# A change to a kernel

A Trainium2 kernel in raw Bass. Each change is traced through the code before it is run; then its result is given, and at the end why.

## The inputs

From the reference program:

~~~python
kernel_name = 'mk_decoder_preln_d2_seqx_r8_51af06'
~~~

The reference program's inputs, by name, type and shape:

~~~text
x: float32 [32, 128, 128]
ctx_1024: float32 [32, 128, 128]
itok_S_0_31: int32 [128]
L0_attn_W_DQ: float32 [64, 8]
L0_attn_W_UQ: float32 [8, 64]
L0_attn_W_DKV: float32 [128, 8]
L0_attn_W_UKV: float32 [16, 128]
L0_attn_W_QR: float32 [64, 8]
L0_attn_W_KR: float32 [64, 8]
L0_attn_W_O: float32 [8, 8]
L0_attn_q_norm_w: float32 [8]
L0_attn_k_norm_w: float32 [8]
L0_xattn_Wq: float32 [128, 128]
L0_xattn_Wkv: float32 [128, 16]
L0_xattn_Wc: float32 [128, 128]
L0_ffn_wf: float32 [128, 128]
L0_ffn_uf: float32 [128, 128]
L0_ffn_bf: float32 [128]
L0_ffn_wi: float32 [128, 128]
L0_ffn_ui: float32 [128, 128]
L0_ffn_bi: float32 [128]
L0_ffn_wc: float32 [128, 128]
L0_ffn_uc: float32 [128, 128]
L0_ffn_bc: float32 [128]
L0_ffn_wo: float32 [128, 128]
L0_ffn_uo: float32 [128, 128]
L0_ffn_bo: float32 [128]
L0_ffn_in_c: float32 [128]
L1_attn_Wq: float32 [128, 128]
L1_attn_bq: float32 [128]
L1_attn_Wk: float32 [128, 128]
L1_attn_bk: float32 [128]
L1_attn_Wv: float32 [128, 128]
L1_attn_bv: float32 [128]
L1_attn_Wp: float32 [128, 128]
L1_attn_bp: float32 [128]
L1_attn_Wo: float32 [128, 128]
L1_attn_bo: float32 [128]
L1_attn_u: float32 [1, 16, 1, 8]
L1_attn_v: float32 [1, 16, 1, 8]
L1_ffn_w_gate: float32 [16, 128]
L1_ffn_w1_e: float32 [16, 64, 128]
L1_ffn_w3_e: float32 [16, 64, 128]
L1_ffn_w2_e: float32 [16, 128, 64]
L1_ffn_w1_s: float32 [128, 128]
L1_ffn_w3_s: float32 [128, 128]
L1_ffn_w2_s: float32 [128, 128]
~~~

## The kernel

This version passes the check below. Parts that the changes do not touch are left out, as marked.

~~~python
from contextlib import ExitStack
import concourse.bass as bass
from concourse import mybir
F32 = mybir.dt.float32
BF16 = mybir.dt.bfloat16
I32 = mybir.dt.int32
ALU = mybir.AluOpType
ACT = mybir.ActivationFunctionType
AX = mybir.AxisListType
NB, S, D = 32, 128, 128
H, HD = 16, 8
R, PT = 4, 4
GW = 32
# ... lines 14 to 17 left out
STACK, USED = 64, 48
LEFT_SLOTS = ((0, 3, 1), (3, 2, 1), (5, 1, 1))
# ... lines 20 to 25 stand in the diff
EX, FW = 16, 64
TILES = EX * FW // 128 + 1
class Phase:
    pass
def wait(eng, sem, count):
    if isinstance(count, int) and count <= 0:
        return
    eng.wait_ge(sem, count)
def at(i, n=1):
    return bass.ds(i, n)
MANY = 99
def body_pairs(eng, body, tail=1):
    body(0, 0, NB - 1)
    body(1, 1, NB - 2)
    with eng.Fori(1, NB // 2 - tail) as pair:
        b = pair * 2
        body(b, 0, MANY)
# ... lines 43 to 48 stand in the diff
    body(1, 1, groups - 2)
    with eng.Fori(1, groups // 2 - 1) as pair:
        g = pair * 2
        body(g, 0, MANY)
        body(g + 1, 1, MANY)
    body(groups - 2, 0, 1)
    body(groups - 1, 1, 0)
def decoder(nc, t, out):
    with ExitStack() as ctx:
        def sb(name, shape, dt=F32):
            return ctx.enter_context(nc.sbuf_tensor(name, shape, dt))
        def sems(prefix, names):
            return [ctx.enter_context(nc.semaphore(f"{prefix}_{n}")) for n in names.split()]
        X = sb("X", [S, NB, D])
        consts = sb("consts", [128, C_END])
        ident = consts[:, C_ID:C_ID + 128]
        identb = sb("identb", [128, 128], BF16)
        causal4 = sb("causal4", [128, PT, 128], BF16)
        psum = ctx.enter_context(nc.psum_tensor("psum", [128, 8, 512], F32))
        bank = [psum[:, i, :] for i in range(8)]
# ... lines 69 to 76 left out
        xnT = sb("xnT", [D, S])
        squares = sb("squares", [S, 2 * H, HD])
# ... lines 79 to 84 stand in the diff
        kT = sb("kT", [128, 2, H // 2, S], BF16)
        values = sb("values", [S, 2, H, GW])
        outT = sb("outT", [128, R, S])
        negmax = sb("negmax", [S, 2, PT])
        probs = sb("probs", [S, 2, PT, S])
        probsT = sb("probsT", [S, 2, PT, S])
        recip = sb("recip", [S, H])
        attn = sb("attn", [S, 1, H, HD])
# ... lines 93 to 106 left out
        attnT = sb("attnT", [H * HD, S])
        stacks = sb("stacks", [S, 3, H, STACK], BF16)
        staged = sb("staged", [S, 3, H, HD])
        rest = sb("rest", [S, H, HD])
        v_stage = sb("v_stage", [S, 2, H, HD])
        KEYS = 192
        ctxT = sb("ctxT", [D, NB, S])
        w_qx = sb("w_qx", [D, D])
# ... lines 115 to 128 stand in the diff
        cell0 = sb("cell0", [D, 1])
        half_bias = sb("half_bias", [D, 2])
# ... lines 131 to 134 left out
        seqT = sb("seqT", [D, NB, S])
# ... lines 136 to 146 left out
        summed = sb("summed", [S, 2, PT, S])
# ... lines 148 to 152 left out
        xn4 = sb("xn4", [S, 4, D])
        itok = sb("itok", [1, S], I32)
# ... lines 155 to 160 stand in the diff
        w_down = sb("w_down", [128, TILES, D])
        spread = yT[0:3 * EX, 0:TILES - 1, :]
        spreadb = sb("spreadb", [3 * EX, TILES - 1, 128], BF16)
        xT = summed[:, :, :, :]
        scores4 = sb("scores4", [S, 4, EX])
        top = sb("top", [S, 4, 4, 2, 2])
# ... lines 167 to 188 left out
        k0 = Phase()
# ... lines 190 to 192 left out
        [A.proj, A.sq, A.ms, A.mse, A.rr, A.qn, A.qtop, A.kn1, A.kn2, A.kn, A.ktop, A.split, A.vst, A.v,
         A.qT_ps, A.qT, A.kT_ps, A.kT, A.s, A.mx, A.p, A.pT_ps, A.pT, A.o, A.oT, A.oT_ps, A.rec, A.on, A.x] = sems(
            "a", "proj sq ms mse rr qn qtop kn1 kn2 kn ktop split vst v qT_ps qT kT_ps kT s mx p pT_ps pT o "
            "oT oT_ps rec on x")
        norm = sems("norm", "stats aggr var rstd xn xnT_ps xnT")
        def share_norm(q, base):
            q.base = base
            q.stats, q.aggr, q.var, q.rstd, q.xn, q.xnT_ps, q.xnT = norm
        share_norm(A, 0)
        A.summed, A.mixed, A.out_free, A.attn_free = A.s, A.p, A.on, A.x
        A.scores, A.prob_bank, A.out_bank = quads[0:2], bank[2:4], bank[4]
# ... lines 204 to 218 stand in the diff
        share_norm(C, 2 * NB)
        C.ln_bank = bank[2]
        STEP_GROUPS = NB // 4
        C.gate_bank = bank[0:2]
        C.h_bank, C.hT_bank = bank[4:6], bank[6:8]
        P = Phase()
        [P.proj, P.q2, P.q, P.k, P.split, P.vst, P.v, P.bias, P.q2T_ps, P.q2T, P.qT_ps, P.qT, P.kT_ps, P.kT,
         P.e, P.es, P.s, P.add, P.mx, P.p, P.pT_ps, P.pT, P.o, P.oT, P.oT_ps, P.rec, P.on, P.aT_ps, P.aT,
         P.y, P.x, P.bqs, P.zeroed, P.pos, P.skewed, P.placed] = sems(
# ... lines 228 to 230 left out
        def operand_slots(which):
            return RIGHT_SLOTS if which == K else LEFT_SLOTS
        def splits(n, which=0):
            return SPLIT_STEPS * (3 * n + which + 1)
        P.summed, P.mixed, P.out_free, P.attn_free = P.add, P.p, P.x, P.aT_ps
        P.score_bank = quads[0:2]
# ... lines 237 to 242 stand in the diff
        share_norm(E, 3 * NB + NB // 4)
        E.ln_bank = bank[5]
        E.y_bank, E.turn_bank = bank[0:2], bank[2:4]
# ... lines 246 to 292 left out
        F.combine_bank, F.y_bank, F.ln_bank, F.gate_bank = bank[4], bank[5], bank[6], bank[7]
# ... lines 294 to 300 left out
        def ln_stats(dve, q, b, prev):
# ... lines 302 to 312 left out
        def turn_xn(pe, q, n, free, free_count):
            wait(pe, q.xn, q.base + n + 1)
            wait(pe, free, free_count)
            pe.transpose(q.ln_bank[:, 0:S], xn[:, 0, :], ident).then_inc(q.xnT_ps, 1)
        def save_xnT(act, q, n, dst, free, free_count):
            wait(act, q.xnT_ps, q.base + n + 1)
            wait(act, free, free_count)
            act.activation(dst, q.ln_bank[:, 0:S], ACT.Copy).then_inc(q.xnT, 1)
        def split_heads(pool, which, slots, sem, count, begin):
            src, stack = staged[:, which, :, :], stacks[:, which, :, :].rearrange("s h (t d) -> s h t d", d=HD)
            def part(i):
                first, n, step = slots[i]
# ... lines 325 to 337 left out
        def part_slots(which, slots, i):
            first, n, step = slots[i]
            return stacks[:, which, :, :].rearrange("s h (t d) -> s h t d", d=HD)[:, :, first:first + (n - 1) * step + 1:step, :]
        def first_part(act, which, slots, src, sem):
            n = slots[0][1]
            act.activation(part_slots(which, slots, 0), src.unsqueeze(2).broadcast_to([S, H, n, HD]), ACT.Copy).then_inc(sem, 1)
        def other_parts(dve, which, slots, sem, count):
            wait(dve, sem, count)
            dve.tensor_tensor(rest[:, :, :], staged[:, which, :, :], part_slots(which, slots, 0)[:, :, 0, :], ALU.subtract).then_inc(sem, 1)
            wait(dve, sem, count + 1)
            n = slots[1][1]
            dve.tensor_copy(part_slots(which, slots, 1), rest[:, :, :].unsqueeze(2).broadcast_to([S, H, n, HD])).then_inc(sem, 1)
            wait(dve, sem, count + 2)
            dve.tensor_tensor(part_slots(which, slots, 2)[:, :, 0, :], rest[:, :, :], part_slots(which, slots, 1)[:, :, 0, :],
                              ALU.subtract).then_inc(sem, 1)
        def turn_stack(pe, q, which, sem):
            turned = q.head_bank.bitcast(BF16).rearrange("k (t s) -> k t s", s=S)
            for t in range(H // 2):
                last = pe.transpose(turned[:, t, :], stacks[:, which, 2 * t:2 * t + 2, :].rearrange("s h k -> s (h k)"), identb[:, :])
            last.then_inc(sem, 1)
        def save_stack(act, q, ps, sem, dst, n, free=None, free_count=0):
            wait(act, ps, n + 1)
            if free is not None:
                wait(act, free, free_count)
# ... lines 362 to 384 stand in the diff
            wait(pool, q.xn, q.base + n)
            pool.tensor_tensor(out=rstd[:, :], in0=vareps[:, :], in1=minus_half[:, 0:1], op=ALU.pow).then_inc(q.rstd, 1)
        def ln_apply(dve, q, b, n):
            wait(dve, q.rstd, q.base + n + 1)
            wait(dve, q.xnT_ps, q.base + n)
            dve.tensor_scalar(xn[:, :, :], X[:, at(b), :], meanvar[:, 0:1], rstd[:, 0:1],
                              ALU.subtract, ALU.mult).then_inc(q.xn, 1)
        def row_max(dve, q, n, r):
            wait(dve, q.summed, n * R + r + 1)
            wait(dve, q.p, n * R + r - 1)
            scores = q.scores[r % 2]
# ... lines 396 to 400 left out
        def exps(act, q, n, r):
            wait(act, q.mx, n * R + r + 1)
            wait(act, q.pT_ps, n * R + r - 1)
            for p in range(PT):
                last = act.activation(probs[:, r % 2, p, :], q.scores[r % 2][:, p, :], ACT.Exp,
                                      bias=negmax[:, r % 2, p:p + 1], scale=1.0)
            last.then_inc(q.p, 1)
        def turn_probs(pe, q, n, r):
            wait(pe, q.mixed, n * R + r + 1)
            wait(pe, q.pT, n * R + r - 1)
            for p in range(PT):
                last = pe.transpose(q.prob_bank[r % 2][:, p * S:(p + 1) * S], q.probs[:, r % 2, p, :], ident)
            last.then_inc(q.pT_ps, 1)
        def save_probsT(dve, q, n, r):
            wait(dve, q.pT_ps, n * R + r + 1)
            wait(dve, q.o, n * R + r - 1)
            dve.tensor_copy(probsT[:, r % 2, :, :].rearrange("s p k -> s (p k)"), q.prob_bank[r % 2]).then_inc(q.pT, 1)
        def weigh_values(pe, q, n, par, r):
# ... lines 419 to 427 left out
        def save_outT(act, q, n):
            wait(act, q.o, (n + 1) * R)
            wait(act, q.oT_ps, n)
            act.activation(outT[:, :, :].rearrange("k r s -> k (r s)"), q.out_bank, ACT.Copy).then_inc(q.oT, 1)
# ... lines 432 to 436 left out
        def normalise(dve, q, n, denominators=None):
            turned = q.out_bank.rearrange("s (h k) -> s h k", h=H)
# ... lines 439 to 461 left out
        def _(sp):
# ... lines 463 to 518 left out
            for g in range(NG):
                sp.wait_ge(F.x, g + 1)
                sp.dma_start(out[4 * g:4 * g + 4].rearrange("b s d -> s b d"), X[:, 4 * g:4 * g + 4, :]).then_inc(done.out, 16)
            sp.wait_ge(done.out, 16 * NG)
        @block.gpsimd
        def _(pool):
            pool.dma_start(X[:, :, :], t["x"].rearrange("b s d -> s b d")).then_inc(ld.x, 16)
            pool.memset(stacks[:, :, :, :], 0.0).then_inc(k0.zero, 1)
            pool.memset(values[:, :, :, :], 0.0).then_inc(k0.ones, 1)
            pool.wait_ge(k0.ones, 1)
# ... lines 529 to 535 stand in the diff
                wait(pool, A.mse, n + 1)
# ... lines 537 to 540 left out
            def residual(n):
                wait(pool, A.on, n + 1)
                pool.tensor_tensor(out=X[:, at(n), :], in0=X[:, at(n), :],
                                   in1=attn[:, :, :, :].rearrange("s a h d -> s a (h d)"), op=ALU.add).then_inc(A.x, 1)
            def place_v(n, par):
                wait(pool, A.vst, n + 1)
                wait(pool, A.o, (n - 1) * R)
                pool.sem_inc(k0.carry, 1)
# ... lines 549 to 559 left out
            for n in range(3):
                ln_rstd(pool, A, n)
# ... lines 562 to 564 left out
                    place_v(0, 0)
# ... lines 566 to 594 stand in the diff
                ln_group_rstd(pool, C, 0)
                with pool.Fori(1, STEP_GROUPS) as g:
                    ln_group_rstd(pool, C, g)
            recurrence()
            def relative_attention():
                def place_v(n, par):
                    wait(pool, P.vst, n + 1)
                    wait(pool, P.o, (n - 1) * R)
                    pool.tensor_tensor(out=values[:, par, :, 0:HD], in0=v_stage[:, par, :, :],
                                       in1=bias_rows[:, 4, :].rearrange("s (h d) -> s h d", h=H), op=ALU.add).then_inc(P.v, 1)
# ... lines 605 to 608 left out
                def split(n, which):
# ... lines 610 to 671 left out
        def _(dve):
# ... lines 673 to 705 left out
            def query_parts(n):
                wait(dve, A.qtop, n + 1)
                other_parts(dve, QUERY, LEFT_SLOTS, A.split, 6 * n)
# ... lines 709 to 766 left out
            row_max(dve, A, 0, 0)
# ... lines 768 to 828 stand in the diff
                def cell(s):
                    wait(dve, C.f, s + 1)
                    dve.scalar_tensor_tensor(out=keep[:, :], in0=gates[:, 0, :], scalar=1.0, in1=cell2[:, :],
                                             op0=ALU.add, op1=ALU.mult).then_inc(C.keep, 1)
                    wait(dve, C.c, s + 1)
                    dve.scalar_tensor_tensor(out=fresh[:, :], in0=gates[:, 1, :], scalar=1.0, in1=gates[:, 2, :],
                                             op0=ALU.add, op1=ALU.mult).then_inc(C.fresh, 1)
                    wait(dve, C.fresh, s + 1)
                    dve.scalar_tensor_tensor(out=cell2[:, :], in0=keep[:, :], scalar=0.5, in1=fresh[:, :],
                                             op0=ALU.mult, op1=ALU.add).then_inc(C.cell, 1)
                dve.wait_ge(ld.g, LOADS_C)
                dve.tensor_scalar(uc[:, :, :], uc[:, :, :], 0.5, None, ALU.mult).then_inc(C.scaled, 1)
                dve.tensor_scalar(half_bias[:, :], gate_bias[:, 0:2], 0.5, None, ALU.mult).then_inc(C.scaled, 1)
# ... lines 842 to 874 left out
            def relative_attention():
                proj = P.ln_bank[:, 128:512].rearrange("s (w h d) -> s w h d", w=3, h=H)
                def rows(i):
# ... lines 878 to 1088 left out
        def _(act):
# ... lines 1090 to 1128 left out
            for n in range(3):
# ... lines 1130 to 1134 left out
                if n == 0:
                    top_key(0)
                    save_stack(act, A, A.qT_ps, A.qT, qT[:, 0, :, :], 0)
                    save_stack(act, A, A.kT_ps, A.kT, kT[:, 0, :, :], 0)
            exps(act, A, 0, 0)
# ... lines 1140 to 1202 stand in the diff
            def recurrence():
                def activate(s, par):
                    wait(act, C.g, s + 1)
                    bank_g = C.gate_bank[par].rearrange("m (g s) -> m g s", g=4)
                    act.activation(gates[:, 0, :], bank_g[:, 0, :], ACT.Tanh, bias=half_bias[:, 0:1], scale=0.5).then_inc(C.f, 1)
                    act.activation(gates[:, 1, :], bank_g[:, 1, :], ACT.Tanh, bias=half_bias[:, 1:2], scale=0.5)
                    act.activation(gates[:, 2, :], bank_g[:, 2, :], ACT.Tanh, bias=gate_bias[:, 2:3], scale=1.0).then_inc(C.c, 1)
                act.wait_ge(B.x, NB)
                act.wait_ge(C.scaled, 2)
                def save_group(g):
                    wait(act, C.xnT_ps, C.base + g + 1)
                    act.activation(seqT[:, at(4 * g, 4), :], C.ln_bank.rearrange("d (b s) -> d b s", b=4), ACT.Copy).then_inc(C.xnT, 1)
                def body(g, left):
                    for k in range(4):
                        activate(4 * g + k, k % 2)
                        if left >= 2 and k == 2:
                            save_group(g + 2)
# ... lines 1220 to 1225 left out
                def squash(g, par):
                    wait(act, C.z, g + 1)
                    wait(act, C.hT_ps, g - 1)
                    act.activation(hidden[:, par, :, :].rearrange("o b s -> o (b s)"), C.h_bank[par], ACT.Tanh,
                                   bias=gate_bias[:, 3:4], scale=1.0).then_inc(C.h, 1)
# ... lines 1231 to 1364 left out
        def _(pe):
# ... lines 1366 to 1376 left out
            def project(n):
                wait(pe, A.xnT, n + 1)
                wait(pe, A.kn, n)
                wait(pe, A.vst, n)
                pe.matmul(A.proj_bank, xnT[:, :], wblk[:, :, :, :].rearrange("e w h d -> e (w h d)"),
                          start=True, stop=True).then_inc(A.proj, 1)
            def score(n, par, r):
# ... lines 1384 to 1388 left out
                for p in range(PT):
                    last = pe.matmul(bank[r % 2][:, p * S:(p + 1) * S], rows_of(qT[:, par, :, :], r, p),
                                     rows_of(kT[:, par, :, :], r, p), start=False, stop=(p == PT - 1),
                                     skip_group_check=True)
                last.then_inc(A.s, 1)
            def turn_queries(n):
                wait(pe, A.split, 6 * n + 3)
                wait(pe, A.kT, n)
                turn_stack(pe, A, QUERY, A.qT_ps)
# ... lines 1398 to 1428 left out
            for n in range(3):
# ... lines 1430 to 1432 left out
                if n == 0:
                    turn_queries(0)
                    turn_keys(0)
            score(0, 0, 0)
            score(0, 0, 1)
            body_pairs(pe, body, tail=2)
            turn_out(pe, A, NB - 1)
# ... lines 1440 to 1506 stand in the diff
            cross_attention()
            def recurrence():
                def inputs(s, par):
                    wait(pe, C.c, s - 1)
                    for g in range(3):
                        pe.matmul(C.gate_bank[par][:, g * S:(g + 1) * S].unsqueeze(1), wx[:, g, :], seqT[:, at(s), :],
# ... lines 1513 to 1564 left out
            def relative_attention():
                def project(n):
                    wait(pe, P.xnT, P.base + n + 1)
                    pe.matmul(P.ln_bank[:, 128:512], xnT[:, :], wqkv[:, :, :].rearrange("e w d -> e (w d)"),
                              start=True, stop=True).then_inc(P.proj, 1)
# ... lines 1570 to 1585 left out
                def score(n, par, r):
                    if r == 0:
                        wait(pe, P.kT, n + 1)
                    wait(pe, P.add, n * R + r - 1)
                    for p in range(PT):
                        last = pe.matmul(P.score_bank[r % 2][:, p, :], rows_of(qT[:, par, :, :], r, p),
                                         rows_of(kT[:, par, :, :], r, p), start=True, stop=True)
                    last.then_inc(P.s, 1)
                def body(b, par, left):
                    later = not isinstance(b, int) or b > 0
# ... lines 1596 to 1799 left out
~~~

## The check

Each version is built for the chip and then run in the instruction-level simulator with its race detector on. The run must end, and the outputs must be finite and agree with the reference within bounds. A version can fail by a data race, a semaphore race, a deadlock, NaN or inf, wrong values, a read of memory that it has not written, or a refusal by the build. The simulator fills memory that was never written with NaN and refuses most reads of bytes that still belong to an earlier tile.

## Change 1, to the kernel above

~~~diff
--- before.py
+++ after.py
@@ -20,6 +20,7 @@
 RIGHT_SLOTS = ((1, 3, 2), (2, 2, 2), (0, 1, 1))
 SPLIT_STEPS = 4
 QUERY, KEY = 1, 2
+MAX_SLOT = 56
 C_ID, C_CAUSAL, C_HEAD, C_REP, C_SIN = 0, 128, 256, 272, 400
 C_TIE_G, C_TIE_E, C_PARTS = 528, 544, 800
 C_END = 802
@@ -43,6 +44,14 @@
         body(b + 1, 1, MANY)
     for b in range(NB - 2 * tail, NB):
         body(b, b % 2, NB - 1 - b)
+def body_quads(eng, body):
+    for b in range(4):
+        body(b, b, NB - 1 - b)
+    with eng.Fori(1, NB // 4 - 1) as quad:
+        for k in range(4):
+            body(quad * 4 + k, k, MANY)
+    for b in range(NB - 4, NB):
+        body(b, b % 4, NB - 1 - b)
 def group_pairs(eng, body):
     groups = NB // 4
     body(0, 0, groups - 1)
@@ -79,6 +88,7 @@
         ms = sb("ms", [S, 2 * H])
         ms_eps = sb("ms_eps", [S, 2 * H])
         rr = sb("rr", [S, 2 * H])
+        rowmax = sb("rowmax", [S, 2, H])
         kn1 = sb("kn1", [S, H, HD])
         kn2 = sb("kn2", [S, H, HD])
         qT = sb("qT", [128, 2, H // 2, S], BF16)
@@ -115,14 +125,13 @@
         w_kv = sb("w_kv", [D, 2 * HD])
         w_kvx = sb("w_kvx", [D, 2, STACK // HD, HD])
         w_cx = sb("w_cx", [D, D])
-        k3T = sb("k3T", [128, 2, KEYS])
+        BOTH = 128
+        one_rows = sb("one_rows", [128, 1])
+        k3T = sb("k3T", [128, 2, 2 * BOTH])
         key_top = sb("key_top", [128, KEYS], BF16)
         key_rest = sb("key_rest", [128, KEYS])
-        kstack = sb("kstack", [128, 2, KEYS], BF16)
-        kvT = sb("kvT", [128, S])
-        v8 = sb("v8", [S, 2, GW])
-        probs3 = sb("probs3", [S, 2, PT, KEYS])
-        denom = sb("denom", [S, 2, H])
+        kstack = sb("kstack", [128, 4, KEYS], BF16)
+        v8 = sb("v8", [S, 2, 2, GW])
         wx = sb("wx", [D, 4, D])
         uc = sb("uc", [D, 4, D])
         gate_bias = sb("gate_bias", [D, 4])
@@ -155,6 +164,7 @@
         gathered = pos_score[:, :, :, :]
         yT = sb("yT", [D, NB, S])
         y_stage = hidden[:, :, :, :]
+        shiftedT = seqT[:, 16:24, :].rearrange("k a s -> k (a s)").bitcast(BF16).rearrange("k (a t s) -> k a t s", a=2, t=H // 2)
         w_gate = sb("w_gate", [D, EX])
         w_up1 = sb("w_up1", [D, TILES, 128])
         w_up3 = sb("w_up3", [D, TILES, 128])
@@ -204,15 +214,17 @@
         A.ln_bank, A.proj_bank, A.head_bank = bank[5], bank[6], bank[7]
         A.probs, A.shared_v, A.stacked = probs, None, True
         B = Phase()
-        [B.proj, B.q, B.k, B.kv, B.ksum, B.split, B.ks, B.vT_ps, B.v, B.qT_ps, B.qT, B.s, B.mx, B.p, B.ab,
-         B.pT_ps, B.pT, B.o, B.oT, B.oT_ps, B.rec, B.on, B.aT_ps, B.aT, B.y, B.x] = sems(
-            "b", "proj q k kv ksum split ks vT_ps v qT_ps qT s mx p ab pT_ps pT o oT oT_ps rec on aT_ps aT y "
+        [B.proj, B.q, B.kv, B.split, B.ks, B.vT_ps, B.v, B.qT_ps, B.qT, B.s, B.mx, B.nm, B.again_ps, B.again,
+         B.s2, B.s2b, B.p, B.pb, B.o, B.oT, B.oT_ps, B.rec, B.on, B.aT_ps, B.aT, B.y, B.x] = sems(
+            "b", "proj q kv split ks vT_ps v qT_ps qT s mx nm again_ps again s2 s2b p pb o oT oT_ps rec on aT_ps aT y "
             "x")
         share_norm(B, NB)
-        B.summed, B.mixed, B.out_free, B.attn_free = B.s, B.ab, B.x, B.aT_ps
-        B.scores = [psum[:, 2 * i:2 * i + 2, 0:2 * KEYS].rearrange("s b (h k) -> s b h k", h=2) for i in range(2)]
-        B.prob_bank, B.out_bank, B.ln_bank, B.head_bank = bank[4:6], bank[6], bank[7], bank[7]
-        B.probs, B.shared_v, B.stacked = probs, v8, True
+        B.attn_free = B.aT_ps
+        B.max_space = psum[:, 0:2, 0:2 * KEYS].rearrange("s b (h k) -> s b h k", h=2)
+        B.attn_space, B.y_space = bank[0][:, 2 * KEYS:2 * KEYS + S], bank[1][:, 2 * KEYS:2 * KEYS + D]
+        B.score_bank, B.sum_bank, B.out_bank, B.ln_bank, B.head_bank = bank[2:4], bank[4], bank[5], bank[6], bank[7]
+        B.stacked = True
+        probs_sum = probs
         C = Phase()
         [C.g, C.f, C.c, C.keep, C.fresh, C.cell, C.zero_cell, C.scaled, C.z, C.h, C.hT_ps, C.x] = sems(
             "c", "g f c keep fresh cell zero_cell scaled z h hT_ps x")
@@ -237,6 +249,7 @@
         P.scores = [summed[:, i, :, :] for i in range(2)]
         P.prob_bank, P.out_bank, P.ln_bank, P.pos_bank, P.head_bank = bank[2:4], bank[4], bank[5], bank[6], bank[7]
         P.probs, P.shared_v, P.stacked = probs, None, True
+        P.attn_space, P.y_space = P.out_bank[:, 144:144 + S], P.out_bank[:, 272:272 + D]
         E = Phase()
         [E.by_pool, E.by_dve, E.by_act, E.mm, E.ev, E.st, E.turned, E.x] = sems(
             "e", "by_pool by_dve by_act mm ev st turned x")
@@ -362,23 +375,24 @@
             act.activation(dst.rearrange("k t s -> k (t s)"), q.head_bank.bitcast(BF16), ACT.Copy).then_inc(sem, 1)
         def head(r, p):
             return 8 * (r // 2) + 2 * p + r % 2
-        def rows_of(turned, r, p):
+        def rows_of(turned, r, p, used=USED):
             half = (r % 2) * STACK
-            return turned[half:half + USED, head(r, p) // 2, :]
+            return turned[half:half + used, head(r, p) // 2, :]
         def turn_attn(pe, q, n):
             wait(pe, q.on, n + 1)
             wait(pe, q.aT, n)
-            pe.transpose(q.out_bank[:, 144:144 + S], attn[:, 0, :, :].rearrange("s h d -> s (h d)"), ident).then_inc(q.aT_ps, 1)
+            pe.transpose(q.attn_space, attn[:, 0, :, :].rearrange("s h d -> s (h d)"), ident).then_inc(q.aT_ps, 1)
         def save_attnT(act, q, n):
             wait(act, q.aT_ps, n + 1)
             wait(act, q.y, n)
-            act.activation(attnT[:, :], q.out_bank[:, 144:144 + S], ACT.Copy).then_inc(q.aT, 1)
+            act.activation(attnT[:, :], q.attn_space, ACT.Copy).then_inc(q.aT, 1)
         def output(pe, q, n, weights):
             wait(pe, q.aT, n + 1)
-            pe.matmul(q.out_bank[:, 272:272 + D], attnT[:, :], weights, start=True, stop=True).then_inc(q.y, 1)
+            wait(pe, q.x, n)
+            pe.matmul(q.y_space, attnT[:, :], weights, start=True, stop=True).then_inc(q.y, 1)
         def residual_y(dve, q, n):
             wait(dve, q.y, n + 1)
-            dve.tensor_tensor(X[:, at(n), :], X[:, at(n), :], q.out_bank[:, 272:272 + D].unsqueeze(1), ALU.add)\
+            dve.tensor_tensor(X[:, at(n), :], X[:, at(n), :], q.y_space.unsqueeze(1), ALU.add)\
                .then_inc(q.x, 1)
         def ln_rstd(pool, q, n):
             wait(pool, q.var, q.base + n + 1)
@@ -529,7 +543,9 @@
             pool.memset(values[:, :, :, HD:HD + 1], 1.0).then_inc(k0.ones, 1)
             pool.memset(minus_half[:, :], -0.5).then_inc(k0.half, 1)
             pool.memset(w_kvx[:, :, :, :], 0.0).then_inc(k0.kvzero, 1)
-            pool.memset(v8[:, :, :], 0.0).then_inc(k0.kvzero, 1)
+            pool.memset(v8[:, :, :, :], 0.0).then_inc(k0.kvzero, 1)
+            pool.wait_ge(k0.kvzero, 2)
+            pool.memset(v8[:, :, :, HD:HD + 1], 1.0).then_inc(k0.kvzero, 1)
             pool.memset(pos_rows[:, :, :, 0:1], 0.0).then_inc(P.zeroed, 1)
             pool.wait_ge(k0.half, 1)
             def rms_rsqrt(n):
@@ -566,29 +582,45 @@
             body_pairs(pool, body, tail=2)
             residual(NB - 1)
             def cross_attention():
-                def key_sum(n, par):
-                    wait(pool, B.k, 2 * (n + 1))
-                    pool.tensor_tensor(out=k3T[:, par, 64:128], in0=k3T[:, par, 0:64], in1=k3T[:, par, 128:192],
-                                       op=ALU.add).then_inc(B.ksum, 1)
-                def mix(n, r):
-                    wait(pool, B.p, n * R + r + 1)
-                    wait(pool, B.pT_ps, n * R + r - 1)
-                    pool.tensor_tensor(out=probs[:, r % 2, :, :], in0=probs3[:, r % 2, :, 0:128],
-                                       in1=probs3[:, r % 2, :, 64:192], op=ALU.add).then_inc(B.ab, 1)
-                def body(b, par, left):
-                    mix(b, 0)
-                    if left >= 1:
-                        key_sum(b + 1, 1 - par)
-                    mix(b, 1)
-                    mix(b, 2)
-                    if left >= 2:
-                        ln_rstd(pool, B, b + 2)
-                    mix(b, 3)
+                def key_top_1(n, par):
+                    wait(pool, B.kv, n + 1)
+                    wait(pool, B.ks, 4 * n)
+                    pool.sem_inc(k0.carry, 1)
+                    pool.tensor_copy(key_top[:, :], k3T[:, par, 0:KEYS]).then_inc(B.ks, 1)
+                def key_top_2(n):
+                    wait(pool, B.ks, 4 * n + 2)
+                    pool.sem_inc(k0.carry, 1)
+                    pool.tensor_copy(key_top[:, :], key_rest[:, :]).then_inc(B.ks, 1)
+                def query_parts(n, par):
+                    wait(pool, B.q, 2 * n + 2)
+                    pool.sem_inc(k0.carry, 1)
+                    pool.tensor_tensor(out=rest[:, :, :], in0=staged[:, par, :, :], in1=part_slots(par, LEFT_SLOTS, 0)[:, :, 0, :],
+                                       op=ALU.subtract).then_inc(B.split, 1)
+                    wait(pool, B.split, 3 * n + 1)
+                    pool.sem_inc(k0.carry, 1)
+                    twice = LEFT_SLOTS[1][1]
+                    pool.tensor_copy(part_slots(par, LEFT_SLOTS, 1), rest[:, :, :].unsqueeze(2).broadcast_to([S, H, twice, HD]))\
+                        .then_inc(B.split, 1)
+                    wait(pool, B.split, 3 * n + 2)
+                    pool.tensor_tensor(out=part_slots(par, LEFT_SLOTS, 2)[:, :, 0, :], in0=rest[:, :, :],
+                                       in1=part_slots(par, LEFT_SLOTS, 1)[:, :, 0, :], op=ALU.subtract).then_inc(B.split, 1)
+                def body(b, four, left):
+                    par = four % 2
+                    if left >= 2:
+                        query_parts(b + 2, par)
+                        key_top_1(b + 2, par)
+                    if left >= 3:
+                        ln_rstd(pool, B, b + 3)
+                    if left >= 2:
+                        key_top_2(b + 2)
                 pool.wait_ge(A.x, NB)
-                ln_rstd(pool, B, 0)
-                key_sum(0, 0)
-                ln_rstd(pool, B, 1)
-                body_pairs(pool, body)
+                for n in range(2):
+                    ln_rstd(pool, B, n)
+                    query_parts(n, n)
+                    key_top_1(n, n)
+                    key_top_2(n)
+                ln_rstd(pool, B, 2)
+                body_quads(pool, body)
             cross_attention()
             def recurrence():
                 pool.wait_ge(B.x, NB)
@@ -768,61 +800,76 @@
             body_pairs(dve, body, tail=2)
             normalise(dve, A, NB - 1)
             def cross_attention():
-                def key_stack(n, par):
-                    keys = k3T[:, par, :]
-                    wait(dve, B.ksum, n + 1)
-                    wait(dve, B.ks, 4 * n)
-                    dve.tensor_copy(key_top[:, :], keys).then_inc(B.ks, 1)
+                def key_rest_of(n, par):
                     wait(dve, B.ks, 4 * n + 1)
-                    dve.scalar_tensor_tensor(out=key_rest[:, :], in0=key_top[:, :], scalar=consts[:, C_PARTS:C_PARTS + 1], in1=keys,
-                                             op0=ALU.mult, op1=ALU.add).then_inc(B.ks, 1)
-                    wait(dve, B.ks, 4 * n + 2)
-                    dve.tensor_copy(key_top[:, :], key_rest[:, :]).then_inc(B.ks, 1)
+                    dve.scalar_tensor_tensor(out=key_rest[:, :], in0=key_top[:, :], scalar=consts[:, C_PARTS:C_PARTS + 1],
+                                             in1=k3T[:, par, 0:KEYS], op0=ALU.mult, op1=ALU.add).then_inc(B.ks, 1)
+                def key_stack(n, four):
                     wait(dve, B.ks, 4 * n + 3)
-                    wait(dve, B.s, (n - 1) * R)
-                    dve.scalar_tensor_tensor(out=kstack[:, par, :], in0=key_top[:, :], scalar=consts[:, C_PARTS + 1:C_PARTS + 2],
+                    wait(dve, B.s2, (n - 3) * R)
+                    wait(dve, B.s2b, (n - 3) * 2)
+                    dve.scalar_tensor_tensor(out=kstack[:, four, :], in0=key_top[:, :], scalar=consts[:, C_PARTS + 1:C_PARTS + 2],
                                              in1=key_rest[:, :], op0=ALU.mult, op1=ALU.add).then_inc(B.ks, 1)
-                def query_parts(n):
-                    wait(dve, B.q, 2 * n + 2)
-                    other_parts(dve, QUERY, LEFT_SLOTS, B.split, 3 * n)
-                def body(b, par, left):
-                    row_max(dve, B, b, 1)
-                    save_probsT(dve, B, b, 0)
-                    row_max(dve, B, b, 2)
-                    if not isinstance(b, int) or b > 0:
-                        normalise(dve, B, b - 1, denom[:, 1 - par, :].unsqueeze(2))
+                def largest(n, par, r):
+                    wait(dve, B.s, n * R + r + 1)
+                    if r == 0:
+                        wait(dve, B.nm, 2 * (n - 1))
+                    first = head(r, 0)
+                    dve.tensor_reduce(rowmax[:, par, first:first + 2 * PT - 1:2].rearrange("s (b h) -> s b h", b=2), B.max_space,
+                                      AX.X, ALU.max, negate=True).then_inc(B.mx, 1)
+                def place_max(n, par):
+                    top, low = stacks[:, par, :, MAX_SLOT:MAX_SLOT + 1], stacks[:, par, :, MAX_SLOT + 1:MAX_SLOT + 2]
+                    wait(dve, B.mx, (n + 1) * R)
+                    wait(dve, B.qT_ps, n + 1)
+                    dve.tensor_copy(top, rowmax[:, par, :].unsqueeze(2)).then_inc(B.nm, 1)
+                    wait(dve, B.nm, 2 * n + 1)
+                    dve.tensor_tensor(low, rowmax[:, par, :].unsqueeze(2), top, ALU.subtract).then_inc(B.nm, 1)
+                def body(b, four, left):
+                    par = four % 2
+                    later = not isinstance(b, int) or b > 0
                     if left >= 1:
-                        query_parts(b + 1)
-                    if left >= 2:
-                        ln_stats(dve, B, b + 2, b + 2)
-                    save_probsT(dve, B, b, 1)
-                    row_max(dve, B, b, 3)
-                    if not isinstance(b, int) or b > 0:
+                        largest(b + 1, 1 - par, 1)
+                    if later:
+                        normalise(dve, B, b - 1)
+                    if left >= 3:
+                        ln_stats(dve, B, b + 3, b + 3)
+                    if left >= 1:
+                        largest(b + 1, 1 - par, 2)
+                    if later:
                         residual_y(dve, B, b - 1)
+                    if left >= 2:
+                        key_rest_of(b + 2, par)
                     if left >= 1:
-                        key_stack(b + 1, 1 - par)
-                    if left >= 2:
-                        ln_apply(dve, B, b + 2, b + 2)
-                    save_probsT(dve, B, b, 2)
-                    if left >= 1:
-                        row_max(dve, B, b + 1, 0)
-                    save_probsT(dve, B, b, 3)
+                        largest(b + 1, 1 - par, 3)
+                        place_max(b + 1, 1 - par)
+                    if left >= 2:
+                        key_stack(b + 2, (four + 2) % 4)
+                    if left >= 3:
+                        ln_apply(dve, B, b + 3, b + 3)
+                    if left >= 2:
+                        largest(b + 2, par, 0)
                 dve.wait_ge(ld.b, LOADS_B)
                 dve.tensor_scalar(w_qx[:, :], w_qx[:, :], SCALE, None, ALU.mult).then_inc(k0.wqx, 1)
                 dve.wait_ge(k0.kvzero, 1)
                 for slots, cols in [(slice(0, USED // HD), w_kv[:, 0:HD]), (slice(USED // HD, USED // HD + 1), w_kv[:, HD:2 * HD])]:
                     n = slots.stop - slots.start
                     dve.tensor_copy(w_kvx[:, :, slots, :], cols.unsqueeze(1).unsqueeze(1).broadcast_to([D, 2, n, HD])).then_inc(k0.wqx, 1)
+                dve.tensor_reduce(one_rows[:, :], ident.rearrange("s (a t) -> s a t", a=2)[:, :, MAX_SLOT:MAX_SLOT + 2], AX.XY, ALU.add)\
+                   .then_inc(k0.wqx, 1)
                 dve.wait_ge(A.x, NB)
-                ln_stats(dve, B, 0, 0)
-                ln_apply(dve, B, 0, 0)
-                query_parts(0)
-                key_stack(0, 0)
-                ln_stats(dve, B, 1, 1)
-                ln_apply(dve, B, 1, 1)
-                row_max(dve, B, 0, 0)
-                body_pairs(dve, body)
-                normalise(dve, B, NB - 1, denom[:, 1, :].unsqueeze(2))
+                for n in range(2):
+                    ln_stats(dve, B, n, n)
+                    ln_apply(dve, B, n, n)
+                    key_rest_of(n, n)
+                    key_stack(n, n)
+                ln_stats(dve, B, 2, 2)
+                ln_apply(dve, B, 2, 2)
+                for r in range(R):
+                    largest(0, 0, r)
+                place_max(0, 0)
+                largest(1, 1, 0)
+                body_quads(dve, body)
+                normalise(dve, B, NB - 1)
                 residual_y(dve, B, NB - 1)
             cross_attention()
             def recurrence():
@@ -1140,63 +1187,75 @@
             body_pairs(act, body, tail=2)
             save_outT(act, A, NB - 1)
             def cross_attention():
-                def save_q(n):
+                def save_q(n, par):
                     wait(act, B.proj, n + 1)
-                    wait(act, B.split, 3 * n)
+                    wait(act, B.split, 3 * (n - 1))
                     queries = B.ln_bank[:, 128:256].rearrange("s (h d) -> s h d", h=H)
-                    act.activation(staged[:, QUERY, :, :], queries, ACT.Copy).then_inc(B.q, 1)
-                    wait(act, B.qT_ps, n)
-                    first_part(act, QUERY, LEFT_SLOTS, queries, B.q)
+                    act.activation(staged[:, par, :, :], queries, ACT.Copy).then_inc(B.q, 1)
+                    wait(act, B.again_ps, n - 1)
+                    first_part(act, par, LEFT_SLOTS, queries, B.q)
                 def save_kv(n, par):
+                    wait(act, B.proj, n + 1)
                     wait(act, B.ks, 4 * (n - 1))
-                    for c in range(2):
-                        act.activation(k3T[:, par, 128 * c:128 * c + 64], B.ln_bank[:, 256 + 64 * c:320 + 64 * c], ACT.Copy).then_inc(B.k, 1)
-                    wait(act, B.vT_ps, n)
-                    act.activation(kvT[:, :], B.ln_bank[:, 256:384], ACT.Copy).then_inc(B.kv, 1)
+                    wait(act, B.vT_ps, n - 1)
+                    act.activation(k3T[:, par, :], B.ln_bank[:, 256:512], ACT.Identity, bias=one_rows[:, 0:1], scale=1.0).then_inc(B.kv, 1)
                 def save_v(n, par):
                     wait(act, B.vT_ps, n + 1)
                     wait(act, B.o, (n - 1) * R)
-                    act.activation(v8[:, par, 0:HD], B.ln_bank[:, 384 + USED:384 + USED + HD], ACT.Copy).then_inc(B.v, 1)
-                def exps3(n, par, r):
-                    wait(act, B.mx, n * R + r + 1)
-                    wait(act, B.ab, n * R + r - 1)
-                    wait(act, B.on, n - 1)
-                    for p in range(PT):
-                        h = r * PT + p
-                        last = act.activation(probs3[:, r % 2, p, :], B.scores[r % 2][:, p // 2, p % 2, :], ACT.Exp,
-                                              bias=negmax[:, r % 2, p:p + 1], scale=1.0, accum_out=denom[:, par, h:h + 1])
-                    last.then_inc(B.p, 1)
-                def body(b, par, left):
-                    exps3(b, par, 1)
+                    act.activation(v8[:, par, :, 0:HD], B.ln_bank[:, 0:256].rearrange("s (w k) -> s w k", w=2)[:, :, USED:USED + HD],
+                                   ACT.Copy).then_inc(B.v, 1)
+                def save_queries(n, par):
+                    save_stack(act, B, B.qT_ps, B.qT, qT[:, par, :, :], n, B.s, (n - 1) * R)
+                def save_again(n, par):
+                    wait(act, B.again_ps, n + 1)
+                    wait(act, B.s2, (n - 1) * R)
+                    wait(act, B.s2b, (n - 1) * 2)
+                    act.activation(shiftedT[:, par, :, :].rearrange("k t s -> k (t s)"), B.head_bank.bitcast(BF16), ACT.Copy)\
+                       .then_inc(B.again, 1)
+                def exps_turned(n, r):
+                    wait(act, B.s2, n * R + r + 1)
+                    wait(act, B.o, n * R + r - 1)
+                    act.activation(probsT[:, r % 2, :, :].rearrange("k p s -> k (p s)"), B.score_bank[r % 2], ACT.Exp).then_inc(B.p, 1)
+                def exps_sum(n, j):
+                    wait(act, B.s2b, 2 * n + j + 1)
+                    wait(act, B.o, n * R + 2 * j - 2)
+                    act.activation(probs_sum[:, j, :, :].rearrange("k p s -> k (p s)"), B.sum_bank, ACT.Exp).then_inc(B.pb, 1)
+                def body(b, four, left):
+                    par = four % 2
+                    later = not isinstance(b, int) or b > 0
+                    if later:
+                        save_outT(act, B, b - 1)
+                    exps_turned(b, 0)
+                    exps_turned(b, 1)
+                    exps_sum(b, 0)
+                    if left >= 2:
+                        save_q(b + 2, par)
+                        save_kv(b + 2, par)
+                    if later:
+                        save_attnT(act, B, b - 1)
+                    if left >= 2:
+                        save_v(b + 2, par)
+                    exps_turned(b, 2)
+                    exps_turned(b, 3)
+                    exps_sum(b, 1)
+                    if left >= 2:
+                        save_queries(b + 2, par)
                     if left >= 1:
-                        save_v(b + 1, 1 - par)
-                    if not isinstance(b, int) or b > 0:
-                        save_outT(act, B, b - 1)
-                    exps3(b, par, 2)
-                    if not isinstance(b, int) or b > 0:
-                        save_attnT(act, B, b - 1)
-                    if left >= 1:
-                        save_stack(act, B, B.qT_ps, B.qT, qT[:, 1 - par, :, :], b + 1)
-                    exps3(b, par, 3)
-                    if left >= 2:
-                        save_xnT(act, B, b + 2, xnT[:, :], B.proj, b + 2)
-                    if left >= 1:
-                        exps3(b + 1, 1 - par, 0)
-                    if left >= 2:
-                        save_q(b + 2)
-                        save_kv(b + 2, par)
+                        save_again(b + 1, 1 - par)
+                    if left >= 3:
+                        save_xnT(act, B, b + 3, xnT[:, :], B.proj, b + 3)
                 act.wait_ge(A.x, NB)
-                act.wait_ge(k0.kvzero, 2)
-                save_xnT(act, B, 0, xnT[:, :], B.proj, 0)
-                save_q(0)
-                save_kv(0, 0)
-                save_v(0, 0)
-                save_stack(act, B, B.qT_ps, B.qT, qT[:, 0, :, :], 0)
-                save_xnT(act, B, 1, xnT[:, :], B.proj, 1)
-                save_q(1)
-                save_kv(1, 1)
-                exps3(0, 0, 0)
-                body_pairs(act, body)
+                act.wait_ge(k0.kvzero, 3)
+                act.wait_ge(k0.wqx, 4)
+                for n in range(2):
+                    save_xnT(act, B, n, xnT[:, :], B.proj, n)
+                    save_q(n, n)
+                    save_kv(n, n)
+                    save_v(n, n)
+                    save_queries(n, n)
+                save_xnT(act, B, 2, xnT[:, :], B.proj, 2)
+                save_again(0, 0)
+                body_quads(act, body)
                 save_outT(act, B, NB - 1)
                 save_attnT(act, B, NB - 1)
             cross_attention()
@@ -1440,67 +1499,120 @@
             def cross_attention():
                 def project(n):
                     wait(pe, B.xnT, B.base + n + 1)
+                    wait(pe, B.v, n)
                     pe.matmul(B.ln_bank[:, 128:256], xnT[:, :], w_qx[:, :], start=True, stop=True)
-                    pe.matmul(B.ln_bank[:, 256:384].unsqueeze(1), w_kvx[:, :, :, :].rearrange("e a t d -> e (a t d)"), ctxT[:, at(n), :],
-                              start=True, stop=True).then_inc(B.proj, 1)
+                    both = w_kvx[:, :, :, :].rearrange("e a t d -> e (a t d)")
+                    pe.matmul(B.ln_bank[:, 256:384].unsqueeze(1), both, ctxT[:, at(n), :], start=True, stop=True)
+                    sums = B.ln_bank[:, 384:512].rearrange("s (c k) -> s c k", c=2)
+                    for c in range(2):
+                        last = pe.matmul(sums, both, ctxT[:, at(n), c * 64:(c + 1) * 64].broadcast_to([D, 2, 64]),
+                                         start=(c == 0), stop=(c == 1))
+                    last.then_inc(B.proj, 1)
                 def turn_v(n, par):
                     wait(pe, B.kv, n + 1)
-                    pe.transpose(B.ln_bank[:, 384:512],
-                                 kvT[:, :], ident).then_inc(B.vT_ps, 1)
-                def turn_queries(n):
-                    wait(pe, B.v, n + 1)
+                    wait(pe, B.q, 2 * n + 2)
+                    for w in range(2):
+                        last = pe.transpose(B.ln_bank[:, w * 128:(w + 1) * 128], k3T[:, par, w * 128:(w + 1) * 128], ident)
+                    last.then_inc(B.vT_ps, 1)
+                def turn_queries(n, par):
                     wait(pe, B.split, 3 * n + 3)
-                    turn_stack(pe, B, QUERY, B.qT_ps)
-                def score(n, par, r):
+                    wait(pe, B.qT, n)
+                    wait(pe, B.again, n - 1)
+                    turn_stack(pe, B, par, B.qT_ps)
+                def turn_again(n, par, turned_before):
+                    wait(pe, B.nm, 2 * n + 2)
+                    wait(pe, B.qT, turned_before)
+                    turn_stack(pe, B, par, B.again_ps)
+                def score(n, par, four, r):
                     if r == 0:
                         wait(pe, B.qT, n + 1)
                         wait(pe, B.ks, 4 * (n + 1))
+                    wait(pe, B.mx, n * R + r)
+                    for p in range(PT):
+                        last = pe.matmul(B.max_space[:, p // 2, p % 2, :], rows_of(qT[:, par, :, :], r, p),
+                                         kstack[(r % 2) * STACK:(r % 2) * STACK + USED, four, :], start=True, stop=True)
+                    last.then_inc(B.s, 1)
+                def moving(par, r):
+                    half, first = (r % 2) * STACK, head(r, 0) // 2
+                    return shiftedT[half:half + STACK, par, first:first + PT, :].rearrange("k t s -> k (t s)")
+                def score_turned(n, par, four, r):
+                    if r == 0:
+                        wait(pe, B.again, n + 1)
                     wait(pe, B.p, n * R + r - 1)
+                    half = (r % 2) * STACK
+                    pe.matmul(B.score_bank[r % 2], kstack[half:half + STACK, four, 0:BOTH], moving(par, r),
+                              start=True, stop=True).then_inc(B.s2, 1)
+                def score_sums(n, par, four, j):
+                    wait(pe, B.pb, 2 * n + j)
+                    for half in range(2):
+                        rows = slice(half * STACK, (half + 1) * STACK)
+                        last = pe.matmul(B.sum_bank[rows, :], kstack[rows, four, BOTH:KEYS], moving(par, 2 * j + half),
+                                         start=True, stop=True)
+                    last.then_inc(B.s2b, 1)
+                def weigh(n, par, r):
+                    wait(pe, B.p, n * R + r + 1)
+                    if r == 0:
+                        wait(pe, B.v, n + 1)
+                        wait(pe, B.on, n)
                     for p in range(PT):
-                        last = pe.matmul(B.scores[r % 2][:, p // 2, p % 2, :], rows_of(qT[:, par, :, :], r, p),
-                                         kstack[(r % 2) * STACK:(r % 2) * STACK + USED, par, :], start=True, stop=True)
-                    last.then_inc(B.s, 1)
-                def body(b, par, left):
+                        pe.matmul(B.out_bank[p * GW:(p + 1) * GW, r * S:(r + 1) * S], v8[:, par, 0, :], probsT[:, r % 2, p, :],
+                                  start=True, stop=False, skip_group_check=True)
+                    wait(pe, B.pb, 2 * n + r // 2 + 1)
+                    rows = slice((r % 2) * STACK, (r % 2 + 1) * STACK)
+                    for p in range(PT):
+                        last = pe.matmul(B.out_bank[p * GW:(p + 1) * GW, r * S:(r + 1) * S], v8[rows, par, 1, :],
+                                         probs_sum[rows, r // 2, p, :], start=False, stop=True, skip_group_check=True)
+                    last.then_inc(B.o, 1)
+                def body(b, four, left):
+                    par, next_four, after_four = four % 2, (four + 1) % 4, (four + 2) % 4
                     later = not isinstance(b, int) or b > 0
-                    score(b, par, 2)
-                    turn_probs(pe, B, b, 0)
+                    score_turned(b, par, four, 0)
+                    score_turned(b, par, four, 1)
+                    score_sums(b, par, four, 0)
                     if left >= 1:
-                        turn_v(b + 1, 1 - par)
+                        score(b + 1, 1 - par, next_four, 1)
+                    if left >= 2:
+                        project(b + 2)
                     if later:
                         turn_out(pe, B, b - 1)
-                    score(b, par, 3)
-                    turn_probs(pe, B, b, 1)
+                    weigh(b, par, 0)
+                    weigh(b, par, 1)
+                    if left >= 1:
+                        score(b + 1, 1 - par, next_four, 2)
                     if later:
                         turn_attn(pe, B, b - 1)
-                    if left >= 1:
-                        turn_queries(b + 1)
+                    if left >= 2:
+                        turn_v(b + 2, par)
                     if later:
                         output(pe, B, b - 1, w_cx[:, :])
-                    turn_probs(pe, B, b, 2)
+                    score_turned(b, par, four, 2)
+                    score_turned(b, par, four, 3)
                     if left >= 1:
-                        score(b + 1, 1 - par, 0)
-                    weigh_values(pe, B, b, par, 0)
-                    weigh_values(pe, B, b, par, 1)
-                    if left >= 2:
-                        turn_xn(pe, B, b + 2, B.qT, b + 2)
-                    turn_probs(pe, B, b, 3)
+                        score(b + 1, 1 - par, next_four, 3)
+                    score_sums(b, par, four, 1)
+                    if left >= 2:
+                        turn_queries(b + 2, par)
+                    weigh(b, par, 2)
                     if left >= 1:
-                        score(b + 1, 1 - par, 1)
-                    weigh_values(pe, B, b, par, 2)
-                    if left >= 2:
-                        project(b + 2)
-                    weigh_values(pe, B, b, par, 3)
+                        turn_again(b + 1, 1 - par, b + 3 if left >= 2 else NB)
+                    if left >= 2:
+                        score(b + 2, par, after_four, 0)
+                    weigh(b, par, 3)
+                    if left >= 3:
+                        turn_xn(pe, B, b + 3, B.v, b + 3)
                 pe.wait_ge(A.x, NB)
                 pe.wait_ge(k0.wqx, 3)
-                turn_xn(pe, B, 0, B.qT, 0)
-                project(0)
-                turn_v(0, 0)
-                turn_queries(0)
-                turn_xn(pe, B, 1, B.qT, 1)
-                project(1)
-                score(0, 0, 0)
-                score(0, 0, 1)
-                body_pairs(pe, body)
+                for n in range(2):
+                    turn_xn(pe, B, n, B.v, n)
+                    project(n)
+                    turn_v(n, n)
+                    turn_queries(n, n)
+                turn_xn(pe, B, 2, B.v, 2)
+                for r in range(R):
+                    score(0, 0, 0, r)
+                turn_again(0, 0, 2)
+                score(1, 1, 1, 0)
+                body_quads(pe, body)
                 turn_out(pe, B, NB - 1)
                 turn_attn(pe, B, NB - 1)
                 output(pe, B, NB - 1, w_cx[:, :])
~~~

### Trace

1. The diff, in order.
 - `MAX_SLOT = 56` and `body_quads` are added.
 - `rowmax` and `one_rows` are new. `k3T` widens to 256 columns, `kstack` gets four slots and `v8` gets a second plane. `kvT`, `probs3` and `denom` go.
 - `shiftedT` is a BF16 view of `seqT[:, 16:24, :]`.
 - B's semaphores are renamed. `B.max_space` is banks 0-1, columns 0:384. `B.attn_space` is bank 0, columns 384:512, and `B.y_space` is bank 1, columns 384:512. Scores use banks 2-3, sums 4, out 5, ln 6, head 7.
 - The attn/y helpers take `q.attn_space` and `q.y_space`, and `output` gains `wait(pe, q.x, n)`.
 - Pool gains a ones memset in `v8`, and does the query splitting and key tops.
 - DVE, ACT and PE bodies of `cross_attention` are rewritten.

2. Space and views. `probs3` alone frees 2·4·192·4 = 6144 bytes; `k3T`, `kstack` and `v8` grow by 512, 768 and 256. The total shrinks. `shiftedT` needs 2·8·128 = 2048 BF16, and 8·128 FP32 gives exactly that. Recurrence rewrites `seqT` only after `act.wait_ge(B.x, NB)`, by which point every `score_turned` has finished. Earlier users of `seqT`, if any, are in lines left out.

3. Loops. `body_quads` runs 0..3, then quad 1..6 giving 4..27, then 28..31. `four` matches b mod 4 and `left` is 31-b, so `left >= 3` stops at b=28, preparing n=31. Prologue covers n=0, n=1 as far as its first score, and xn for 2. The trip counts agree.

4. Are the new rows written before they are read? `one_rows` sums identity columns 56, 57, 120, 121, so four partitions get 1. ACT waits `k0.wqx` 4 (one, two, one increments). `v8` ones follow both zero memsets, and ACT waits `kvzero` 3. `stacks` slot 7 is zeroed at start and filled by `place_max`, after `B.qT_ps` n+1. The `C_PARTS` values for rows 56 and 57 are not printed, so whether the ones survive the split is not decided by these lines.

5. Arithmetic. Columns 0:64, 64:128 and 128:192 are the A, B and A+B keys. `project` adds both context halves over a broadcast pair, start on c=0 only. The sums plane of `v8` then holds vA+vB on both 64-row halves, with a ones column. The old `mix` gave the same weights and the old `denom` counted all 192 keys, so the result matches.

6. Accumulation flags in `weigh`. Each p writes its own 32-partition quadrant. `start=True` for r, then `start=False` for the same r, complete before the next r's start clears the bits. The Trainium skill's PSUM page gives the clearing as bank × quadrant, so no open group is lost.

7. Buffer reuse. `kstack[four]` waits `B.s2 >= (n-3)*R` and `B.s2b >= (n-3)*2`, so n-4's readers are done. `probs_sum[0]` waits `B.o >= 4n-2`, the end of n-1, r=1; j=1 waits 4n, the end of r=3. `head_bank` alternates: `turn_queries(b+2)` waits again b+1 and `turn_again(b+1)` waits qT b+3. `rowmax[par]` waits `nm` 2(n-1). All cover the last reader.

8. Deadlock, at b=8. PE's `project(10)` needs xnT saved at the end of ACT body 7. `turn_attn(7)` needs `normalise(7)`, which follows `largest(9,1)`, whose score PE has already issued. `score(9,3)` needs `largest(9,2)`, whose score is earlier too. `score(10,0)` needs `key_stack(10)`, which needs pool's `key_top_2(10)`, fed by `save_kv(10)`. No cycle appears; at b=30 `turn_again(31)` waits qT 32, which is reached.

9. Does anything order accesses to banks 0 and 1 among three engines? Take b=8. PE issues `score(9,2)` into banks 0 and 1, with `wait(pe, B.mx, 9*4+2)`, so `largest(9,1)` is done. PE next reaches `turn_attn(7)`, writing bank 0, columns 384:512, on all partitions. Its waits are `q.on` 8 and `q.aT` 7.
 DVE order is `largest(9,1)`, `normalise(7)`, `ln_stats(11)`, `largest(9,2)`. `B.on` reaches 8 at `normalise(7)`, before `largest(9,2)`. `largest(9,2)` waits only `B.s` 39 and reads banks 0 and 1. No wait in `turn_attn` names `B.mx` 39, and none in `largest` names `B.aT_ps`. A PE write and a DVE read of bank 0, in the same quadrants, are unordered and close in time: both become ready about when score 2 ends.

10. The same for the others. ACT's `save_attnT(7)` reads bank 0 after `B.aT_ps`, also unordered with `largest(9,2)`. `output(7)` writes bank 1 after `B.aT` 8 and `B.x` 7, neither of which follows `largest(9,2)`. `residual_y(7)` reads bank 1 on DVE after that reduce; PE's `score(9,3)` waits only `B.mx` 39, which the reduce gives before `residual_y`, so PE may write bank 1 during that read.

11. Do disjoint columns save it? Bytes differ: 0:384 against 384:512. The Trainium skill's PSUM page says two engines in the same bank × quadrant collide even at different addresses, reads against reads included, and asks for guarding by bank. Banks 2-7 of the new code are each handed over by a semaphore; banks 0 and 1 are the exception. Before the change attn and y sat in `out_bank`, with `B.out_free` set to `B.x`.

12. Weighing. Values, counts and slots trace clean on the printed lines. The unordered accesses of step 9 recur from the second batch on, and the check names a PSUM bank conflict as a data race. The remaining doubt is whether the detector judges by bank or by bytes. The forecast is a data race at bank 0, between `turn_attn` and `largest`.

Verdict before the run: it fails with a data race (chance of passing: 38 in 100).

### Result

The version failed with a data race.

~~~text
PsumBankConflict: PSUM bank conflict (core 0): PE WRITE(psum) and the earlier PE WRITE(psum) both use PSUM bank 5, partitions 0-31, and nothing orders them: the earlier instruction is PE instruction #2450 and engine PE is only synchronized with PE instructions through #2437. PSUM collision: two Tensor Engine matmuls from different row tiles (stationary operands at SBUF partitions 0 and 64, tiling mode 64x32) write the same PSUM bank quadrant (partitions 0-31 and 0-31) without ordering. The PE array runs different row tiles of one tiling mode concurrently; on trn2 this is NRT error 1004 (PSUM_COLLISION) at 4 or more fp32 columns per matmul and silently wrong sums at 1-2 columns.
Prior Instruction I-9301 :  PE Matmult wait:S[b_pb]>=1 out=[dt.float32@psum_set+2560:[[4096, 32], [1, 128]]] in=[dt.float32@probs_set:[[1024, 64], [1, 128]], dt.float32@v8_set+32:[[128, 64], [1, 32]]] start_tensor_calc=False stop_tensor_calc=True tile_size=(64, 32) tile_position=(0, 0) 
Current Instruction I-9311 :  PE Matmult wait:S[b_pb]>=1 out=[dt.float32@psum_set+2688:[[4096, 32], [1, 128]]] in=[dt.float32@probs_set+65536:[[1024, 64], [1, 128]], dt.float32@v8_set+8224:[[128, 64], [1, 32]]] start_tensor_calc=False stop_tensor_calc=True tile_size=(64, 32) tile_position=(64, 0) 
~~~

## Trying a fix

The message names two TensorE writes in `weigh`: `psum_set+2560` is bank 5, `r=0`, `p=0`; `psum_set+2688` is `r=1`. Their stationary operands, `v8[rows, par, 1, :]`, start at partitions 0 and 64, so they are different row tiles of mode 64x32 in quadrant 0-31. The `rows = slice(...)` line set this off. Both `r` need only `B.pb` 1, and no wait counts `B.o`, so queue order alone separates them. The sums of each `r` need a wait for `B.o` at `n * R + r`. `score_sums` sends its halves to different quadrants, and `score` waits for `B.mx`. Bank sharing without order also stands at steps 9 and 10: `turn_attn` needs `largest(b + 1, ..., 2)` finished, and `score(b + 1, ..., 3)` needs `residual_y(b - 1)` finished.

~~~diff
--- before.py
+++ after.py
@@ -1559,4 +1559,5 @@
                                   start=True, stop=False, skip_group_check=True)
                     wait(pe, B.pb, 2 * n + r // 2 + 1)
+                    wait(pe, B.o, n * R + r)
                     rows = slice((r % 2) * STACK, (r % 2 + 1) * STACK)
                     for p in range(PT):
@@ -1581,4 +1582,6 @@
                         score(b + 1, 1 - par, next_four, 2)
                     if later:
+                        if left >= 1:
+                            wait(pe, B.mx, (b + 1) * R + 3)
                         turn_attn(pe, B, b - 1)
                     if left >= 2:
@@ -1589,4 +1592,5 @@
                     score_turned(b, par, four, 3)
                     if left >= 1:
+                        wait(pe, B.x, b)
                         score(b + 1, 1 - par, next_four, 3)
                     score_sums(b, par, four, 1)
~~~

`B.o` at `n * R + r` is given by the previous `r`, already issued, so the row tiles become ordered without a deadlock. The reduce for count `(b + 1) * R + 3` needs `score(b + 1, ..., 2)`, issued earlier; `B.x` at `b` needs `output(b - 1)`, also earlier. The last body has no such reduce, and `turn_again` already orders it. Remaining risks are the unprinted `C_PARTS` rows 56 and 57, and conflicts hidden by the early stop. Chance of passing: 73 in 100.

The patched version deadlocked.

~~~text
DeadlockException: Deadlock detected!
simulate(): machine quiescent with 22 timeline(s) still parked — deadlock:
  Core 0: ACT waits for PE, PE waits for ACT.
  The program has branches, so an instruction said to be still to come may never run.
  Core 0: ACT is stuck at I-6339 (Activation, kernel.py:1205): b_o (Sem172) is 2 and must be >= 4. PE I-9358 (Matmult, kernel.py:1564) would add 1, but comes 8 instructions after I-9349, where PE is stuck; 45 more instructions would add to it.
  Core 0: PE is stuck at I-9349 (Matmult, kernel.py:1558): b_p (Sem170) is 2 and must be >= 3. ACT I-6342 (Activation, kernel.py:1218) would add 1, but comes 2 instructions after I-6339, where ACT is stuck; 45 more instructions would add to it.
[cut]
~~~

### A second try, on top of the first

The run shows the bank 5 fault gone; a deadlock it hid now shows. In ACT `body(0)`, `save_v(2, 0)` waits for `B.o` at `(2 - 1) * R`, which is 4, while `b_o` is 2. PE's `weigh(0, 0, 2)` waits for `b_p` at 3, given by `exps_turned(0, 2)`, which ACT issues only after `save_v`. The wait itself is needed: batches 0 and 2 share `v8[:, par]`, and `weigh(0, 0, 3)` still reads it. So the change's place for `save_v` is at fault. It has to come after `exps_sum(b, 1)`, and also after `save_queries(b + 2)`, since `turn_again(b + 1)` waits for `B.qT` before `weigh(b, par, 3)`. After `save_again` suits both, and is still ahead of `save_xnT`, whose `turn_xn` waits for `B.v`. The message is cut.

~~~diff
--- before.py
+++ after.py
@@ -1234,6 +1234,4 @@
                     if later:
                         save_attnT(act, B, b - 1)
-                    if left >= 2:
-                        save_v(b + 2, par)
                     exps_turned(b, 2)
                     exps_turned(b, 3)
@@ -1243,4 +1241,6 @@
                     if left >= 1:
                         save_again(b + 1, 1 - par)
+                    if left >= 2:
+                        save_v(b + 2, par)
                     if left >= 3:
                         save_xnT(act, B, b + 3, xnT[:, :], B.proj, b + 3)
~~~

With `save_v` last but one, all probabilities and turned queries of body `b` leave ACT before it waits, so `weigh(b, par, 3)` can give `B.o` its count. `turn_xn(b + 3)` follows that weighing and finds `B.v` in time; nothing rewrites bank 6 between `turn_v` and `save_v`. Traced through bodies 0 and 1, no other cycle appears. The unprinted `C_PARTS` rows and later, still unreached orderings remain the main doubt. Chance of passing: 75 in 100.

The patched version passed the check.

The runs confirm the `B.o` order and the late `save_v`; the waits on `B.mx` and `B.x` were never tested alone, and nothing ran on a chip. "no wait counts `B.o`" is false: ACT's do, and PE already orders the sums of `r` 0 and 2 through `B.on` and `B.pb`, so the wait adds order at 1 and 3. The two patches together cure the faults, giving up overlap of odd sums and early `save_v`; more `v8` slots would let `save_v` stay early.

## Why change 1 failed

Two TensorE writes from different row tiles of one tiling mode may not go unordered to one bank × quadrant. The check's message gives this rule, and the Trainium skill's PSUM page agrees: queue order is not enough there, and the software has to separate them. ACT raises `B.pb` and the second `B.p` without waiting for the sums of `r=0`, and the four full-height matmuls between did not count as ordering. Before the change `mix` added the shared part into `probs`, so no second, half-height pass was needed; `weigh_values` is left out, but likely read full height.

The second rule: a wait placed ahead of work that its own count depends on can never end, even where the reuse it guards is real. The wait can move behind that work, or the buffer can get more slots.

The page gives error 1004 for such overlap on a chip. Whether the full-height matmuls between would prevent it there was not run.

The trace in hindsight. Right outcome, wrong cause: step 9 blamed bank 0 between `turn_attn` and `largest`; the first fault reported lay in bank 5, between two PE writes.

Step 11 is false: "Banks 2-7 of the new code are each handed over by a semaphore"; in bank 5 no wait orders the half-row matmuls of r=1 after those of r=0, nor those of r=3 after those of r=2; the waits on `B.p` and `B.pb` that stand between do not follow those sums. Step 12 then ends wrongly at "bank 0". Step 6 checked only the flags in `weigh`, not the row tiles.

Step 8 is false at "No cycle appears", and so is step 12's "Values, counts and slots trace clean": the second run deadlocked in batch 0. Step 8 followed `save_kv` and `key_stack` but not the wait of `save_v` on `B.o`.

The bank 0 and 1 fault looks real by the printed lines, but no run showed it: both failing runs stopped in batch 0, before the first `turn_attn`, and the patched version already carries the waits for it.

Offsets 2560 and 2688 begin disjoint blocks of 128 columns, which settles step 12's doubt for two PE writes: the detector judges by bank and quadrant, not by bytes. Step 4 leaves `C_PARTS` open, as unprinted; the patched version's agreement with the reference suggests that the ones survive the split.

To carry over. When a change slices matmul operands to different row tiles of one tiling mode, such as partitions 0-63 and 64-127, check whether both write the same PSUM bank and quadrant, and whether a wait whose count follows the first one's completion stands between them, as `wait(pe, B.mx, n * R + r)` does in `score`, by way of the reduce that waits for `B.s`. Then, for each wait that guards a reused buffer, check that its count does not need work which the waiting engine issues later.
